# A change to a kernel

A Trainium2 kernel in Tile. Each change is traced through the code before it is run; then its result is given, and at the end why.

## The inputs

From the reference program:

~~~python
kernel_name = 'mk_recurrent_d2_jaxref_r4_040c70'
~~~

The reference program's inputs, by name, type and shape:

~~~text
L0_attn_x: float32 [1, 2048, 512]
L0_attn_Wk: float32 [512, 512]
L0_attn_Wv: float32 [512, 512]
L0_attn_Wr: float32 [512, 512]
L0_attn_Wo: float32 [512, 512]
L0_attn_tm_k: float32 [1, 1, 512]
L0_attn_tm_v: float32 [1, 1, 512]
L0_attn_tm_r: float32 [1, 1, 512]
L0_attn_time_decay: float32 [512]
L0_attn_time_first: float32 [512]
L0_attn_ln_g: float32 [512]
L0_attn_ln_b: float32 [512]
L0_ffn_gate_w: float32 [2, 512]
L0_ffn_w_gate: float32 [2, 2048, 512]
L0_ffn_w_up: float32 [2, 2048, 512]
L0_ffn_w_down: float32 [2, 512, 2048]
L1_attn_Wq_sem: float32 [512, 512]
L1_attn_Wk_sem: float32 [512, 128]
L1_attn_Wq_geo: float32 [512, 512]
L1_attn_Wk_geo: float32 [512, 128]
L1_attn_Wv: float32 [512, 256]
L1_attn_Wo: float32 [1024, 512]
L1_attn_logit_scale: float32 [16]
L1_ffn_shared_w1: float32 [2, 512, 352]
L1_ffn_shared_b1: float32 [2, 352]
L1_ffn_shared_w2: float32 [2, 352, 512]
L1_ffn_shared_b2: float32 [2, 512]
L1_ffn_routed_w1: float32 [16, 512, 352]
L1_ffn_routed_b1: float32 [16, 352]
L1_ffn_routed_w2: float32 [16, 352, 512]
L1_ffn_routed_b2: float32 [16, 512]
L1_ffn_centroids: float32 [16, 512]
L1_ffn_bias: float32 [16]
~~~

## The kernel

This version passes the check below. Parts that the changes do not touch are left out, as marked.

~~~python
from contextlib import ExitStack
import concourse.bass as bass
import concourse.tile as tile
from concourse import mybir
from concourse.masks import make_identity
from concourse._compat import with_exitstack
F32 = mybir.dt.float32
AF = mybir.ActivationFunctionType
ALU = mybir.AluOpType
AX = mybir.AxisListType
PSUM = bass.MemoryType.PSUM
P = 128
T = 2048
D = 512
NT = T // P
NC = D // P
TB = 512
NTB = T // TB
EPS = 1e-5
E0 = 2
FF = 2048
NQ = 4
FQ = FF // NQ
NFQ = FQ // P
RB = 256
NRB = T // RB
VEC = ("tm_k", "tm_v", "tm_r", "decay", "first", "ln_g", "ln_b")
H = 16
HKV = 4
DH = 32
DV = 64
MB = 64
LW = 256
REMOTE = T - LW
NBLK = REMOTE // MB
KP = 32
KA = KP + LW
MASKED = -1.0e9
PADDED = -2.0e9
FULL = (0, 14, 15)
ROPE_BASE = 10000.0
NR = 16
NS = 2
NE = NR + NS
KR = 4
F1 = 352
FCH = (128, 128, 96)
def bc(ap, axis, shape):
    return ap.unsqueeze(axis).to_broadcast(shape)
@with_exitstack
def tile_kernel(ctx: ExitStack, tc: tile.TileContext, a: dict):
    nc = tc.nc
    const = ctx.enter_context(tc.tile_pool(name="const", bufs=1))
    big = ctx.enter_context(tc.tile_pool(name="big", bufs=1))
    small = ctx.enter_context(tc.tile_pool(name="small", bufs=4))
    xres = big.tile([P, NT, D], F32, name="xres")
    acc = big.tile([P, NT, D], F32, name="acc")
    xT = big.tile([P, NC, T + 1], F32, name="xT")
    ident = const.tile([P, P], F32, name="ident")
    make_identity(nc, ident)
    eps = const.tile([P, 1], F32, name="eps")
    nc.vector.memset(eps, EPS)
    vecs = const.tile([P, len(VEC), NC], F32, name="vecs")
    nc.scalar.dma_start(out=vecs, in_=a["vecs"])
    gate0_w = const.tile([P, NC, E0], F32, name="gate0_w")
    nc.scalar.dma_start(out=gate0_w, in_=a["gate0"])
    cent = const.tile([P, NC, NR], F32, name="cent")
    nc.scalar.dma_start(out=cent, in_=a["cent"])
    rbias = const.tile([P, NR], F32, name="rbias")
    nc.scalar.dma_start(out=rbias, in_=a["rbias"].partition_broadcast(P))
    b1 = const.tile([P, NE, len(FCH)], F32, name="b1")
    nc.scalar.dma_start(out=b1, in_=a["b1"])
    wt0 = const.tile([P, NT, E0], F32, name="wt0")
    gall = const.tile([P, NT, 32], F32, name="gall")
    def vec(name, c):
        i = VEC.index(name)
        return vecs[:, i, c : c + 1]
    def norm_stats(src, n):
        mv = small.tile([P, n, 2], F32, tag=f"mv{n}", name="mv")
        for i in range(n):
            st = small.tile([P, 6], F32, tag="bnst", name="st")
            nc.vector.bn_stats(out=st, in_=src[:, i, :])
            nc.vector.bn_aggr(out=mv[:, i, :], in_=st)
        rstd = small.tile([P, n], F32, tag=f"rstd{n}", name="rstd")
        nc.scalar.activation(rstd, mv[:, :, 1], AF.Sqrt, bias=eps)
        nc.vector.reciprocal(out=rstd, in_=rstd)
        return mv, rstd
    def transposed(pool, src, dst):
        tp = pool.tile([P, NC, P], F32, tag="tp", name="tp")
        for c in range(NC):
            nc.tensor.transpose(tp[:, c, :], src[:, c * P : (c + 1) * P], ident)
        nc.scalar.copy(dst, tp)
    nc.vector.memset(xT[:, :, 0:1], 0.0)
    for i in range(0, NT, 4):
        nc.sync.dma_start(
            out=xres[:, i : i + 4, :],
            in_=a["x"][i * P : (i + 4) * P, :].rearrange("(n p) d -> p n d", p=P),
        )
    with tc.tile_pool(name="n0", bufs=3) as n0, tc.tile_pool(
        name="n0ps", bufs=3, space=PSUM
    ) as n0ps, tc.tile_pool(name="n0g", bufs=1, space=PSUM) as n0g:
        lg = n0g.tile([P, NT, E0], F32, name="lg")
        for i in range(0, NT, 4):
            mv, rstd = norm_stats(xres[:, i : i + 4, :], 4)
            for j in range(4):
                xn = n0.tile([P, D], F32, tag="xn", name="xn")
                nc.vector.tensor_scalar(
                    out=xn, in0=xres[:, i + j, :], scalar1=mv[:, j, 0:1],
                    scalar2=rstd[:, j : j + 1], op0=ALU.subtract, op1=ALU.mult,
                )
                t0 = 1 + (i + j) * P
# ... lines 112 to 117 left out
        m = n0.tile([P, NT], F32, tag="m", name="m")
        nc.vector.tensor_reduce(out=m, in_=lg, axis=AX.X, op=ALU.max)
        pr = n0.tile([P, NT, E0], F32, tag="pr", name="pr")
# ... lines 121 to 133 left out
    rwp = rw.enter_context(tc.tile_pool(name="rwkv_w", bufs=1))
    wk = rwp.tile([P, NC, D], F32, name="wk")
    wv = rwp.tile([P, NC, D], F32, name="wv")
    wr = rwp.tile([P, NC, D], F32, name="wr")
    wo = rwp.tile([P, NC, D], F32, name="wo")
    with tc.tile_pool(name="f0w", bufs=2) as f0w, tc.tile_pool(
        name="f0h", bufs=2
    ) as f0h, tc.tile_pool(name="f0s", bufs=3) as f0s, tc.tile_pool(
        name="f0ps", bufs=3, space=PSUM
    ) as f0ps, tc.tile_pool(name="f0y", bufs=2, space=PSUM) as f0y:
        def load0(e, q):
            wg = f0w.tile([P, NC, FQ], F32, tag="wg", name="wg")
            wu = f0w.tile([P, NC, FQ], F32, tag="wu", name="wu")
            wd = f0w.tile([P, NFQ, D], F32, tag="wd", name="wd")
            nc.sync.dma_start(out=wg, in_=a["w_gate"][e, q])
            nc.sync.dma_start(out=wu, in_=a["w_up"][e, q])
            nc.sync.dma_start(out=wd, in_=a["w_down"][e, q])
            return wg, wu, wd
        def hidden0(w, tb):
            wg, wu, _ = w
            cols = slice(1 + tb * TB, 1 + (tb + 1) * TB)
            hT = f0h.tile([P, NFQ, TB], F32, tag="hT", name="hT")
            for f in range(NFQ):
                pg = f0ps.tile([P, TB], F32, tag="pg", name="pg")
                pu = f0ps.tile([P, TB], F32, tag="pu", name="pu")
                for ps, w_ in ((pg, wg), (pu, wu)):
                    for c in range(NC):
                        nc.tensor.matmul(
                            out=ps, lhsT=w_[:, c, f * P : (f + 1) * P],
                            rhs=xT[:, c, cols], start=(c == 0), stop=(c == NC - 1),
                        )
                sg = f0s.tile([P, TB], F32, tag="sg", name="sg")
                nc.scalar.activation(sg, pg, AF.Silu)
                nc.vector.tensor_tensor(out=hT[:, f, :], in0=sg, in1=pu, op=ALU.mult)
            return hT
        def down0(w, e, q, tb, hT):
            for s in range(TB // P):
                t = tb * (TB // P) + s
                py = f0y.tile([P, D], F32, tag="py", name="py")
                for f in range(NFQ):
                    nc.tensor.matmul(
                        out=py, lhsT=hT[:, f, s * P : (s + 1) * P], rhs=w[2][:, f, :],
                        start=(f == 0), stop=(f == NFQ - 1),
                    )
                wt = wt0[:, t, e : e + 1]
                if e == 0 and q == 0:
                    nc.vector.tensor_scalar(
                        out=acc[:, t, :], in0=py, scalar1=wt, scalar2=None, op0=ALU.mult
                    )
                else:
                    nc.vector.scalar_tensor_tensor(
                        out=acc[:, t, :], in0=py, scalar=wt, in1=acc[:, t, :],
                        op0=ALU.mult, op1=ALU.add,
                    )
        pending = None
        for e in range(E0):
            for q in range(NQ):
                w = load0(e, q)
                for tb in range(NTB):
                    hT = hidden0(w, tb)
                    if pending is not None:
                        down0(*pending)
                    pending = (w, e, q, tb, hT)
        down0(*pending)
        for w_, n in ((wk, "Wk"), (wv, "Wv"), (wr, "Wr"), (wo, "Wo")):
            nc.sync.dma_start(out=w_, in_=a[n])
    with tc.tile_pool(name="rc", bufs=1) as rc, tc.tile_pool(
        name="rb", bufs=1
    ) as rb, tc.tile_pool(name="r1", bufs=1) as r1, tc.tile_pool(
        name="rps", bufs=1, space=PSUM
    ) as rps, tc.tile_pool(name="rtp", bufs=1, space=PSUM) as rtp:
        S4 = [P, NC, RB]
        ones = rc.tile([P, P], F32, name="ones")
        nc.vector.memset(ones, 1.0 / D)
        nge = rc.tile([P, NC], F32, name="nge")
        nc.scalar.activation(nge, vecs[:, VEC.index("decay"), :], AF.Exp)
        nc.vector.tensor_scalar(out=nge, in0=nge, scalar1=-1.0, scalar2=None, op0=ALU.mult)
        st_p = rc.tile([P, NC, RB + 1], F32, name="st_p")
        st_a = rc.tile([P, NC, RB + 1], F32, name="st_a")
        st_b = rc.tile([P, NC, RB + 1], F32, name="st_b")
# ... lines 214 to 216 left out
        for b in range(NRB):
            t0 = b * RB
            cur = xT[:, :, 1 + t0 : 1 + t0 + RB]
            prev = xT[:, :, t0 : t0 + RB]
            diff = rb.tile(S4, F32, tag="diff", name="diff")
            nc.gpsimd.tensor_tensor(out=diff, in0=cur, in1=prev, op=ALU.subtract)
            def mixed(tm, w_, tag):
                xm = rb.tile(S4, F32, tag="xm", bufs=2, name="xm")
                for c in range(NC):
                    nc.vector.scalar_tensor_tensor(
                        out=xm[:, c, :], in0=diff[:, c, :], scalar=vec(tm, c),
                        in1=prev[:, c, :], op0=ALU.mult, op1=ALU.add,
                    )
                ps = rps.tile(S4, F32, tag=tag, name=tag)
# ... lines 231 to 238 left out
            k = rb.tile(S4, F32, tag="k", bufs=2, name="k")
            nc.scalar.copy(k, pk)
            ku = r1.tile(S4, F32, tag="ku", name="ku")
# ... lines 242 to 244 left out
            v = rb.tile(S4, F32, tag="v", name="v")
            nc.scalar.copy(v, pv)
            pr = mixed("tm_r", wr, "pkr")
            r = rb.tile(S4, F32, tag="r", name="r")
# ... lines 249 to 259 left out
            ex = r1.tile([P, 4, NC, RB], F32, tag="ex", name="ex")
            e1, e2, f1, f2 = (ex[:, i] for i in range(4))
            qt = r1.tile(S4, F32, tag="qt", name="qt")
# ... lines 263 to 285 left out
            pm = rps.tile([P, RB], F32, tag="pm", name="pm")
# ... lines 287 to 292 left out
            pq = rps.tile([P, RB], F32, tag="pm", name="pq")
# ... lines 294 to 297 left out
            rs = rb.tile([P, RB], F32, tag="rs", name="rs")
# ... lines 299 to 301 left out
            for c in range(NC):
                nc.scalar.activation(
                    num[:, c, :], num[:, c, :], AF.Identity,
                    bias=vec("ln_b", c), scale=vec("ln_g", c),
                )
            y = rb.tile(S4, F32, tag="y", name="y")
            nc.gpsimd.tensor_tensor(out=y, in0=num, in1=r, op=ALU.mult)
            i0 = t0 // P
            n = RB // P
            nc.scalar.activation(acc[:, i0 : i0 + n, :], acc[:, i0 : i0 + n, :], AF.Silu)
            for s in range(n):
                po = rps.tile([P, D], F32, tag="po", name="po")
                for c in range(NC):
                    nc.tensor.matmul(
                        out=po, lhsT=y[:, c, s * P : (s + 1) * P], rhs=wo[:, c, :],
                        start=(c == 0), stop=(c == NC - 1),
                    )
                g = acc[:, i0 + s, :]
                nc.vector.tensor_tensor(out=g, in0=po, in1=g, op=ALU.mult)
                nc.gpsimd.tensor_tensor(
                    out=xres[:, i0 + s, :], in0=xres[:, i0 + s, :], in1=g, op=ALU.add
                )
            mv, rstd = norm_stats(xres[:, i0 : i0 + n, :], n)
            for s in range(n):
                nc.vector.tensor_scalar(
                    out=acc[:, i0 + s, :], in0=xres[:, i0 + s, :], scalar1=mv[:, s, 0:1],
                    scalar2=rstd[:, s : s + 1], op0=ALU.subtract, op1=ALU.mult,
                )
                transposed(rtp, acc[:, i0 + s, :], xT[:, :, t0 + s * P : t0 + (s + 1) * P])
    rw.close()
    aw = ctx.enter_context(tc.tile_pool(name="attn_w", bufs=1))
    wqs = aw.tile([P, NC, H * DH], F32, name="wqs")
    wqg = aw.tile([P, NC, H * DH], F32, name="wqg")
    woa = aw.tile([P, H * DV // P, D], F32, name="woa")
    kw = ExitStack()
    kwp = kw.enter_context(tc.tile_pool(name="attn_kw", bufs=1, side="right"))
    wks = kwp.tile([P, NC, HKV * DH], F32, name="wks")
    wkg = kwp.tile([P, NC, 3 * HKV * DH // 2], F32, name="wkg")
    wva = kwp.tile([P, NC, HKV * DV], F32, name="wva")
    with tc.tile_pool(name="rt", bufs=1) as rt, tc.tile_pool(
        name="rt2", bufs=2
    ) as rt2, tc.tile_pool(name="rtps", bufs=1, space=PSUM) as rtps, tc.tile_pool(
        name="rtps2", bufs=2, space=PSUM
    ) as rtps2:
        b2 = rt.tile([P, D], F32, name="b2")
        nc.sync.dma_start(out=b2, in_=a["b2"])
        gT = rt.tile([P, NT // 4, P], F32, name="gT")
        lower = rt.tile([P, NR, NR], F32, name="lower")
        nc.gpsimd.memset(lower, 1.0)
        nc.gpsimd.affine_select(
            out=lower, in_=lower, compare_op=ALU.is_gt, fill=0.0, base=0,
            pattern=[[1, NR], [-1, NR]], channel_multiplier=0,
        )
        ps = rtps.tile([P, NT, NR], F32, name="ps")
        for i in range(NT):
            for c in range(NC):
                nc.tensor.matmul(
                    out=ps[:, i, :], lhsT=xT[:, c, i * P : (i + 1) * P], rhs=cent[:, c, :],
                    start=(c == 0), stop=(c == NC - 1),
                )
        sc = rt.tile([P, NT, NR], F32, name="sc")
        nc.scalar.activation(sc, ps, AF.Sigmoid)
        nc.vector.tensor_tensor(out=sc, in0=sc, in1=bc(rbias, 1, [P, NT, NR]), op=ALU.add)
        rank = rt.tile([P, NT, NR], F32, name="rank")
        HT = NT // 4
        C4 = [P, HT, NR, NR]
        for j in range(0, NT, HT):
            s = sc[:, j : j + HT, :]
            other, own = bc(s, 2, C4), bc(s, 3, C4)
            cmp = rt2.tile(C4, F32, tag="cmp", name="cmp")
            tie = rt2.tile(C4, F32, tag="tie", name="tie")
            nc.vector.tensor_tensor(out=cmp, in0=other, in1=own, op=ALU.is_gt)
            nc.vector.tensor_tensor(out=tie, in0=other, in1=own, op=ALU.is_equal)
            nc.gpsimd.tensor_tensor(out=tie, in0=tie, in1=bc(lower, 1, C4), op=ALU.mult)
            nc.vector.tensor_tensor(out=cmp, in0=cmp, in1=tie, op=ALU.add)
            nc.vector.tensor_reduce(
                out=rank[:, j : j + HT, :], in_=cmp, axis=AX.X, op=ALU.add
            )
        nc.vector.memset(gall, 0.0)
        nc.vector.memset(gall[:, :, NR : NR + NS], 1.0)
        g = gall[:, :, 0:NR]
        nc.vector.tensor_scalar(out=g, in0=rank, scalar1=float(KR), scalar2=None, op0=ALU.is_lt)
        nc.vector.tensor_tensor(out=g, in0=g, in1=sc, op=ALU.mult)
        tot = rt.tile([P, NT], F32, name="tot")
        nc.vector.tensor_reduce(out=tot, in_=g, axis=AX.X, op=ALU.add)
        nc.vector.tensor_scalar(out=tot, in0=tot, scalar1=1e-8, scalar2=None, op0=ALU.max)
        nc.vector.reciprocal(out=tot, in_=tot)
        nc.vector.tensor_tensor(out=g, in0=g, in1=bc(tot, 2, [P, NT, NR]), op=ALU.mult)
        for j in range(NT // 4):
            tp = rtps2.tile([P, P], F32, tag="tp", name="tp")
            nc.tensor.transpose(
                tp, gall[:, 4 * j : 4 * j + 4, :].rearrange("p n e -> p (n e)"), ident
            )
            nc.scalar.copy(gT[:, j, :], tp)
        for i in range(NT):
            r0 = 32 * (i % 4)
            pb = rtps2.tile([P, D], F32, tag="pb", name="pb")
            nc.tensor.matmul(
                out=pb, lhsT=gT[r0 : r0 + 32, i // 4, :], rhs=b2[r0 : r0 + 32, :],
                start=True, stop=True,
            )
            nc.vector.tensor_tensor(out=acc[:, i, :], in0=pb, in1=acc[:, i, :], op=ALU.add)
    with tc.tile_pool(name="m1w", bufs=3) as m1w, tc.tile_pool(
        name="m1h", bufs=3
    ) as m1h, tc.tile_pool(name="m1ps", bufs=4, space=PSUM) as m1ps, tc.tile_pool(
        name="m1y", bufs=3, space=PSUM
    ) as m1y:
        def load1(e):
            w1 = m1w.tile([P, NC, F1], F32, tag="w1", name="w1")
            w2 = m1w.tile([P, len(FCH), D], F32, tag="w2", name="w2")
            nc.sync.dma_start(out=w1, in_=a["w1"][e])
            nc.sync.dma_start(out=w2, in_=a["w2"][e])
            return w1, w2
        def hidden1(w, e, tb):
            cols = slice(tb * TB, (tb + 1) * TB)
            hT = m1h.tile([P, len(FCH), TB], F32, tag="hT", name="hT")
            for f, n in enumerate(FCH):
                ph = m1ps.tile([P, TB], F32, tag="ph", name="ph")
                for c in range(NC):
                    nc.tensor.matmul(
                        out=ph[0:n, :], lhsT=w[0][:, c, f * P : f * P + n],
                        rhs=xT[:, c, cols], start=(c == 0), stop=(c == NC - 1),
                    )
                nc.scalar.activation(
                    hT[0:n, f, :], ph[0:n, :], AF.Relu, bias=b1[0:n, e, f : f + 1]
                )
            return hT
        def down1(w, e, tb, hT):
            for s in range(TB // P):
                t = tb * (TB // P) + s
                py = m1y.tile([P, D], F32, tag="py", name="py")
                for f, n in enumerate(FCH):
                    nc.tensor.matmul(
                        out=py, lhsT=hT[0:n, f, s * P : (s + 1) * P], rhs=w[1][0:n, f, :],
                        start=(f == 0), stop=(f == len(FCH) - 1),
                    )
                nc.vector.scalar_tensor_tensor(
                    out=acc[:, t, :], in0=py, scalar=gall[:, t, e : e + 1],
                    in1=acc[:, t, :], op0=ALU.mult, op1=ALU.add,
                )
        pending = None
        for e in range(NE):
            w = load1(e)
            for tb in range(NTB):
                hT = hidden1(w, e, tb)
                if pending is not None:
                    down1(*pending)
                pending = (w, e, tb, hT)
        down1(*pending)
# ... lines 451 to 453 left out
        ):
            nc.sync.dma_start(out=w_, in_=a[n])
    ak = ctx.enter_context(tc.tile_pool(name="attn_k", bufs=1))
    k_sem = ak.tile([P, HKV, KA], F32, name="k_sem")
    k_geo = ak.tile([P, 2, 2, KA], F32, name="k_geo")
    kd_sem = ak.tile([P, H, KP], F32, name="kd_sem")
    kd_geo = ak.tile([P, 2, H, KP], F32, name="kd_geo")
    v_pool = ak.tile([P, HKV, 4 * DV], F32, name="v_pool")
    v_loc = ak.tile([P, LW // P, HKV * DV], F32, name="v_loc")
    sm_sem = ak.tile([P, HKV, 4], F32, name="sm_sem")
    sm_geo = ak.tile([P, 2, 8], F32, name="sm_geo")
    m_pool = ak.tile([P, NT, KP], F32, name="m_pool")
    n_pool = ak.tile([P, NT, KP], F32, name="n_pool")
    with tc.tile_pool(name="kp", bufs=1) as kp, tc.tile_pool(
        name="kp2", bufs=2
    ) as kp2, tc.tile_pool(name="kps", bufs=2, space=PSUM) as kps:
        rep = kp.tile([P, 2, 2, P], F32, name="rep")
        nc.scalar.dma_start(out=rep, in_=a["rep"])
        rows = kp.tile([P, 12], F32, name="rows")
        nc.scalar.dma_start(out=rows, in_=a["rows"])
        ls = kp.tile([P, H], F32, name="ls")
        nc.scalar.dma_start(out=ls, in_=a["logit_scale"].partition_broadcast(P))
        nc.scalar.activation(ls, ls, AF.Exp)
        nc.vector.tensor_scalar(
            out=ls, in0=ls, scalar1=DH ** -0.5, scalar2=None, op0=ALU.mult
        )
        nc.vector.tensor_tensor(
            out=sm_sem, in0=ls.rearrange("p (g h) -> p g h", h=4),
            in1=bc(rows[:, 0:4], 1, [P, HKV, 4]), op=ALU.mult,
        )
        nc.vector.tensor_tensor(
            out=sm_geo, in0=ls.rearrange("p (g h) -> p g h", h=8),
            in1=bc(rows[:, 4:12], 1, [P, 2, 8]), op=ALU.mult,
        )
        nc.gpsimd.memset(m_pool, 1.0)
        nc.gpsimd.memset(n_pool, 0.0)
        for t_, fill in ((m_pool, 0.0), (n_pool, MASKED)):
            nc.gpsimd.affine_select(
                out=t_, in_=t_, compare_op=ALU.is_ge, fill=fill, base=1 - MB,
                pattern=[[P, NT], [-MB, KP]], channel_multiplier=1,
# ... lines 494 to 496 left out
        xp = kp.tile([P, NC, 4, KP], F32, name="xp")
# ... lines 498 to 509 left out
        pv = kps.tile([P, HKV * DV], F32, tag="ps", name="pv")
# ... lines 511 to 522 left out
        for j in range(LW // P):
            pl = kps.tile([P, HKV * DV], F32, tag="ps", name="pl")
# ... lines 525 to 531 left out
        wrep = kp.tile([P, NC, HKV, 4, DH], F32, name="wrep")
# ... lines 533 to 536 left out
        for g in range(HKV):
            pk = kps.tile([P, KA], F32, tag="ps", name="pk")
# ... lines 539 to 551 left out
        kg = kp.tile([P, KA], F32, name="kg")
        nc.vector.memset(kg[:, NBLK:KP], 0.0)
        HP = P // 2
        for tb in range(NTB):
            cols = slice(tb * TB, (tb + 1) * TB)
            cs = kp2.tile([P, TB], F32, tag="cs", name="cs")
            sn = kp2.tile([P, TB], F32, tag="sn", name="sn")
            nc.sync.dma_start(out=cs, in_=a["cos"][:, cols])
            nc.sync.dma_start(out=sn, in_=a["sin"][:, cols])
            for w0, tab in ((0, cs), (HP, sn)):
                pg = kps.tile([P, TB], F32, tag="ps", name="pg")
# ... lines 563 to 568 left out
            kr = kp2.tile([P, TB], F32, tag="kr", name="kr")
# ... lines 570 to 582 left out
        for p in range(2):
            for hf in range(2):
                pk = kps.tile([P, KA], F32, tag="ps", name="pk")
# ... lines 586 to 593 left out
    QB = 256
    with tc.tile_pool(name="aq", bufs=1) as aq, tc.tile_pool(
        name="aq2", bufs=2
    ) as aq2, tc.tile_pool(name="as", bufs=2) as as_, tc.tile_pool(
        name="af", bufs=1
    ) as af, tc.tile_pool(name="ps_q", bufs=2, space=PSUM) as ps_q, tc.tile_pool(
        name="ps_s", bufs=2, space=PSUM
    ) as ps_s, tc.tile_pool(name="ps_t", bufs=1, space=PSUM) as ps_t, tc.tile_pool(
        name="ps_o", bufs=1, space=PSUM
    ) as ps_o:
        m_loc = af.tile([P, KA], F32, name="m_loc")
        n_loc = af.tile([P, KA], F32, name="n_loc")
        def softmax(s, heads, keys, neg):
            sh = [P, heads, keys]
            nc.vector.tensor_tensor(out=s, in0=s, in1=bc(neg, 1, sh), op=ALU.add)
            mx = small.tile([P, heads], F32, tag=f"mx{heads}", name="mx")
            nc.vector.tensor_reduce(out=mx, in_=s, axis=AX.X, op=ALU.max)
            nc.vector.tensor_tensor(out=s, in0=s, in1=bc(mx, 2, sh), op=ALU.subtract)
            nc.scalar.activation(s, s, AF.Exp)
            nc.vector.tensor_reduce(out=mx, in_=s, axis=AX.X, op=ALU.add)
            nc.vector.reciprocal(out=mx, in_=mx)
            nc.vector.tensor_tensor(out=s, in0=s, in1=bc(mx, 2, sh), op=ALU.mult)
        def pooled_tile(i, qs, qg, u, oT):
            cols = slice(u * P, (u + 1) * P)
            ps = ps_s.tile([P, H, KP], F32, tag="ps", name="ps")
# ... lines 619 to 629 left out
            s = as_.tile([P, H, KP], F32, tag="s", name="s")
# ... lines 631 to 634 left out
            pt = ps_t.tile([P, HKV, P], F32, tag="pt", name="pt")
# ... lines 636 to 639 left out
            sT = as_.tile([P, HKV, P], F32, tag="sT", name="sT")
            nc.scalar.copy(sT, pt)
            po = ps_o.tile([P, 2 * HKV, P], F32, tag="po", name="po")
# ... lines 643 to 649 left out
        def full_tile(i, qs, qg, u, oT):
# ... lines 651 to 660 left out
            po = ps_o.tile([P, 2 * HKV, P], F32, tag="po", name="po")
            for g in range(HKV):
                qh = af.tile([P, 3, 4, P], F32, tag="qh", name="qh")
# ... lines 664 to 673 left out
                s = af.tile([P, 4, KA], F32, tag="s", name="s")
                for h in range(4):
                    ps = ps_s.tile([P, KA], F32, tag="ps", name="ps")
# ... lines 677 to 684 left out
                sp = af.tile([P, 4, KP], F32, tag="sp", name="sp")
                nc.gpsimd.tensor_copy(sp, s[:, :, 0:KP])
                pt = ps_t.tile([P, HKV, P], F32, tag="pt", name="pt")
                nc.tensor.transpose(pt[:, 0, :], sp.rearrange("p h k -> p (h k)"), ident)
                sT = as_.tile([P, P], F32, tag="spT", name="spT")
                nc.scalar.copy(sT, pt[:, 0, :])
                for h in range(4):
                    pl = ps_t.tile([P, LW // P, P], F32, tag="pt", name="pl")
# ... lines 693 to 695 left out
                    lT = as_.tile([P, LW // P, P], F32, tag="lT", name="lT")
# ... lines 697 to 709 left out
        for b in range(T // QB):
            tc0 = slice(b * QB, (b + 1) * QB)
            cs = aq2.tile([P, QB], F32, tag="cs", name="cs")
            sn = aq2.tile([P, QB], F32, tag="sn", name="sn")
# ... lines 714 to 717 left out
            qs = aq.tile([P, HKV, QB], F32, tag="qs", name="qs")
            for g in range(HKV):
                pq = ps_q.tile([P, QB], F32, tag="pq", name="pq")
# ... lines 721 to 726 left out
            qg = aq.tile([P, 2, 2, QB], F32, tag="qg", name="qg")
            for p in range(2):
                ab = []
                for hf in range(2):
                    pq = ps_q.tile([P, QB], F32, tag="pq", name="pq")
# ... lines 732 to 738 left out
                t1 = aq.tile([P, QB], F32, tag="t1", name="t1")
                t2 = aq.tile([P, QB], F32, tag="t2", name="t2")
# ... lines 741 to 750 left out
            for u in range(n):
                i = b * n + u
                oT = as_.tile([P, 2 * HKV, P], F32, tag="oT", name="oT")
                (full_tile if i in FULL else pooled_tile)(i, qs, qg, u, oT)
                pw = ps_q.tile([P, D], F32, tag="pw", bufs=1, name="pw")
# ... lines 756 to 764 left out
def _arrays(inp):
    import numpy as np
    def get(n):
        return np.asarray(inp[n])
    def kxn(w):
        k, n = w.shape
        return w.reshape(k // P, P, n).transpose(1, 0, 2)
    def cols(v):
        return v.reshape(NC, P).T
    def padded(v, n, axis):
        w = [(0, 0)] * v.ndim
        w[axis] = (0, n - v.shape[axis])
        return np.pad(v, w)
    o = {"x": get("L0_attn_x").reshape(T, D)}
    names = ("tm_k", "tm_v", "tm_r", "time_decay", "time_first", "ln_g", "ln_b")
    o["vecs"] = np.stack([cols(get("L0_attn_" + n).reshape(D)) for n in names], axis=1)
    for n in ("Wk", "Wv", "Wr", "Wo"):
        o[n] = kxn(get("L0_attn_" + n).T)
    o["gate0"] = kxn(get("L0_ffn_gate_w").T)
    for n in ("w_gate", "w_up"):
        w = get("L0_ffn_" + n).reshape(E0, NQ, FQ, NC, P)
        o[n] = w.transpose(0, 1, 4, 3, 2)
    w = get("L0_ffn_w_down").reshape(E0, D, NQ, NFQ, P)
    o["w_down"] = w.transpose(0, 2, 4, 3, 1)
    o["Wq_sem"] = kxn(get("L1_attn_Wq_sem"))
    w = get("L1_attn_Wq_geo").reshape(D, 2, 8, 2, DH // 2)
    o["Wq_geo"] = kxn(w.transpose(0, 1, 3, 2, 4).reshape(D, H * DH))
    o["Wk_sem"] = kxn(get("L1_attn_Wk_sem"))
    w = get("L1_attn_Wk_geo").reshape(D, HKV, 2, DH // 2).transpose(0, 2, 1, 3)
    w = w.reshape(D, HKV * DH)
    o["Wk_geo"] = kxn(np.concatenate([w, w[:, : HKV * DH // 2]], axis=1))
    o["Wv1"] = kxn(get("L1_attn_Wv"))
    o["Wo1"] = kxn(get("L1_attn_Wo"))
    o["logit_scale"] = get("L1_attn_logit_scale")
    def both(n):
        return np.concatenate([get("L1_ffn_routed_" + n), get("L1_ffn_shared_" + n)], axis=0)
    fp = P * len(FCH)
    o["w1"] = both("w1").reshape(NE, NC, P, F1).transpose(0, 2, 1, 3)
    o["w2"] = padded(both("w2"), fp, 1).reshape(NE, len(FCH), P, D).transpose(0, 2, 1, 3)
    o["b1"] = padded(both("b1"), fp, 1).reshape(NE, len(FCH), P).transpose(2, 0, 1)
    o["b2"] = np.tile(padded(both("b2"), 32, 0), (4, 1))
    o["cent"] = kxn(get("L1_ffn_centroids").T)
    o["rbias"] = get("L1_ffn_bias")
    half = DH // 2
    inv = (1.0 / ROPE_BASE ** (np.arange(0, DH, 2, dtype=np.float32) / DH)).astype(np.float32)
    ang = np.arange(T, dtype=np.float32)[None, :] * inv[:, None]
    o["cos"] = np.tile(np.cos(ang), (P // half, 1)).astype(np.float32)
    o["sin"] = np.tile(np.sin(ang), (P // half, 1)).astype(np.float32)
    r = np.arange(P)
    rep = np.zeros((P, 2, 2, P), np.float32)
    for p in range(2):
        for hf in range(2):
            rep[hf * 64 + (2 * p + r // 64) * half + r % half, p, hf, r] = 1.0
    o["rep"] = rep
    o["rows"] = np.concatenate(
        [r[:, None] // DH == np.arange(4), r[:, None] // half == np.arange(8)], axis=1
    ).astype(np.float32)
    return {n: np.ascontiguousarray(v) for n, v in o.items()}
def kernel(**inputs):
    import concourse.bacc as _bacc
    from concourse.bass_utils import run_bass_kernel_spmd as _run
    nc = _bacc.Bacc("TRN2", target_bir_lowering=False, num_devices=1)
    arrays, aps = {}, {}
    for name, v in _arrays(inputs).items():
        arrays[f"in_{name}_dram"] = v
        aps[name] = nc.dram_tensor(
            f"in_{name}_dram", v.shape, mybir.dt.from_np(v.dtype), kind="ExternalInput"
        ).ap()
    aps["out"] = nc.dram_tensor("out_0_dram", (T, D), F32, kind="ExternalOutput").ap()
    with tile.TileContext(nc) as tc:
        tile_kernel(tc, aps)
    res = _run(nc, [arrays], core_ids=[0])
    return res.results[0]["out_0_dram"].reshape(1, T, D)
~~~

## The check

Each version is built for the chip and then run in the instruction-level simulator with its race detector on. The run must end, and the outputs must be finite and agree with the reference within bounds. A version can fail by a data race, a semaphore race, a deadlock, NaN or inf, wrong values, a read of memory that it has not written, or a refusal by the build. The simulator fills memory that was never written with NaN and refuses most reads of bytes that still belong to an earlier tile. Tile gives a tile its slot at its first write; tiles of one tag take their slots in the order in which the code first writes them, while other ready work may be reordered; a deadlock over slots is found when the kernel is built.

## Change 1, to the kernel above

~~~diff
--- before.py
+++ after.py
@@ -5,6 +5,7 @@
 from concourse.masks import make_identity
 from concourse._compat import with_exitstack
 F32 = mybir.dt.float32
+I32 = mybir.dt.int32
 AF = mybir.ActivationFunctionType
 ALU = mybir.AluOpType
 AX = mybir.AxisListType
@@ -45,6 +46,11 @@
 KR = 4
 F1 = 352
 FCH = (128, 128, 96)
+NF1 = len(FCH)
+W1C = NC * F1
+W2C = NF1 * D
+WPC = W1C + W2C + NF1
+NRT = T * KR // P + NR
 def bc(ap, axis, shape):
     return ap.unsqueeze(axis).to_broadcast(shape)
 @with_exitstack
@@ -68,10 +74,12 @@
     nc.scalar.dma_start(out=cent, in_=a["cent"])
     rbias = const.tile([P, NR], F32, name="rbias")
     nc.scalar.dma_start(out=rbias, in_=a["rbias"].partition_broadcast(P))
-    b1 = const.tile([P, NE, len(FCH)], F32, name="b1")
-    nc.scalar.dma_start(out=b1, in_=a["b1"])
+    upper = const.tile([P, P], F32, name="upper")
+    nc.scalar.dma_start(out=upper, in_=a["upper"])
+    slot = const.tile([P, NT, KR], I32, name="slot")
+    gk = const.tile([P, NT, KR], F32, name="gk")
+    tile_e = const.tile([1, NRT], I32, name="tile_e")
     wt0 = const.tile([P, NT, E0], F32, name="wt0")
-    gall = const.tile([P, NT, 32], F32, name="gall")
     def vec(name, c):
         i = VEC.index(name)
         return vecs[:, i, c : c + 1]
@@ -338,20 +346,28 @@
     wks = kwp.tile([P, NC, HKV * DH], F32, name="wks")
     wkg = kwp.tile([P, NC, 3 * HKV * DH // 2], F32, name="wkg")
     wva = kwp.tile([P, NC, HKV * DV], F32, name="wva")
+    dram = ctx.enter_context(tc.tile_pool(name="rows", bufs=1, space=bass.MemoryType.DRAM))
+    xs = dram.tile([NRT * P, D], F32, name="xs")
+    ys = dram.tile([NRT * P, D], F32, name="ys")
     with tc.tile_pool(name="rt", bufs=1) as rt, tc.tile_pool(
         name="rt2", bufs=2
-    ) as rt2, tc.tile_pool(name="rtps", bufs=1, space=PSUM) as rtps, tc.tile_pool(
-        name="rtps2", bufs=2, space=PSUM
-    ) as rtps2:
-        b2 = rt.tile([P, D], F32, name="b2")
-        nc.sync.dma_start(out=b2, in_=a["b2"])
-        gT = rt.tile([P, NT // 4, P], F32, name="gT")
+    ) as rt2, tc.tile_pool(name="rtps", bufs=1, space=PSUM) as rtps:
         lower = rt.tile([P, NR, NR], F32, name="lower")
         nc.gpsimd.memset(lower, 1.0)
         nc.gpsimd.affine_select(
             out=lower, in_=lower, compare_op=ALU.is_gt, fill=0.0, base=0,
             pattern=[[1, NR], [-1, NR]], channel_multiplier=0,
         )
+        sums = rt.tile([P, P], F32, name="sums")
+        nc.vector.memset(sums, 1.0)
+        first = rt.tile([P, NR, NT], F32, name="first")
+        nc.vector.memset(first, 1.0)
+        nc.vector.memset(first[:, :, 0:1], 0.0)
+        steps = rt.tile([P, NT], F32, name="steps")
+        nc.scalar.dma_start(out=steps, in_=a["tile_no"][0:NT].partition_broadcast(P))
+        nc.vector.tensor_scalar(out=steps, in0=steps, scalar1=float(P), scalar2=None, op0=ALU.mult)
+        tno = rt.tile([1, NRT], F32, name="tno")
+        nc.scalar.dma_start(out=tno, in_=a["tile_no"].unsqueeze(0))
         ps = rtps.tile([P, NT, NR], F32, name="ps")
         for i in range(NT):
             for c in range(NC):
@@ -377,82 +393,207 @@
             nc.vector.tensor_reduce(
                 out=rank[:, j : j + HT, :], in_=cmp, axis=AX.X, op=ALU.add
             )
-        nc.vector.memset(gall, 0.0)
-        nc.vector.memset(gall[:, :, NR : NR + NS], 1.0)
-        g = gall[:, :, 0:NR]
-        nc.vector.tensor_scalar(out=g, in0=rank, scalar1=float(KR), scalar2=None, op0=ALU.is_lt)
-        nc.vector.tensor_tensor(out=g, in0=g, in1=sc, op=ALU.mult)
+        sel = rt.tile([P, NT, NR], F32, name="sel")
+        nc.vector.tensor_scalar(
+            out=sel, in0=rank, scalar1=float(KR), scalar2=None, op0=ALU.is_lt
+        )
+        within = rtps.tile([P, NT, NR], F32, name="within")
+        nc.tensor.matmul(
+            out=within.rearrange("p n e -> p (n e)"), lhsT=upper,
+            rhs=sel.rearrange("p n e -> p (n e)"), start=True, stop=True,
+        )
+        count = rtps.tile([P, NT, NR], F32, name="count")
+        nc.tensor.matmul(
+            out=count.rearrange("p n e -> p (n e)"), lhsT=sums,
+            rhs=sel.rearrange("p n e -> p (n e)"), start=True, stop=True,
+        )
+        cnt = rt.tile([P, NR, NT], F32, name="cnt")
+        nc.scalar.copy(cnt, count.rearrange("p n e -> p e n"))
+        run = rt.tile([P, NR, NT], F32, name="run")
+        nc.vector.tensor_tensor_scan(
+            out=run.rearrange("p e n -> p (e n)"), data0=first.rearrange("p e n -> p (e n)"),
+            data1=cnt.rearrange("p e n -> p (e n)"), initial=0.0, op0=ALU.mult, op1=ALU.add,
+        )
+        full = rt.tile([P, NR, NT], F32, name="full")
+        nc.vector.tensor_tensor(
+            out=full, in0=run[:, :, NT - 1 : NT].to_broadcast([P, NR, NT]),
+            in1=bc(steps, 1, [P, NR, NT]), op=ALU.is_gt,
+        )
+        ntl = rt.tile([P, NR], F32, name="ntl")
+        nc.vector.tensor_reduce(out=ntl, in_=full, axis=AX.X, op=ALU.add)
+        end = rt.tile([P, NR], F32, name="end")
+        nc.vector.tensor_tensor_scan(
+            out=end, data0=sums[:, 0:NR], data1=ntl, initial=0.0, op0=ALU.mult, op1=ALU.add
+        )
+        past = rt.tile([1, NRT, NR], F32, name="past")
+        nc.vector.tensor_tensor(
+            out=past, in0=bc(tno, 2, [1, NRT, NR]), in1=bc(end[0:1], 1, [1, NRT, NR]),
+            op=ALU.is_ge,
+        )
+        te = rt.tile([1, NRT], F32, name="te")
+        nc.vector.tensor_reduce(out=te, in_=past, axis=AX.X, op=ALU.add)
+        nc.vector.tensor_scalar(
+            out=tile_e, in0=te, scalar1=float(NR - 1), scalar2=None, op0=ALU.min
+        )
+        nc.vector.tensor_tensor(out=end, in0=end, in1=ntl, op=ALU.subtract)
+        nc.vector.tensor_tensor(out=run, in0=run, in1=cnt, op=ALU.subtract)
+        nc.vector.scalar_tensor_tensor(
+            out=run, in0=bc(end, 2, [P, NR, NT]), scalar=float(P), in1=run,
+            op0=ALU.mult, op1=ALU.add,
+        )
+        row = rt.tile([P, NT, NR], F32, name="row")
+        nc.vector.tensor_tensor(
+            out=row, in0=within, in1=run.rearrange("p e n -> p n e"), op=ALU.add
+        )
+        slf = rt.tile([P, NT, KR], F32, name="slf")
+        for k in range(KR):
+            for src, dst in ((row, slf), (sc, gk)):
+                one = rt2.tile([P, NT, NR], F32, tag="one", name="one")
+                nc.vector.scalar_tensor_tensor(
+                    out=one, in0=rank, scalar=float(k), in1=src,
+                    op0=ALU.is_equal, op1=ALU.mult,
+                )
+                nc.vector.tensor_reduce(out=dst[:, :, k], in_=one, axis=AX.X, op=ALU.add)
+        nc.vector.tensor_copy(slot, slf)
         tot = rt.tile([P, NT], F32, name="tot")
-        nc.vector.tensor_reduce(out=tot, in_=g, axis=AX.X, op=ALU.add)
+        nc.vector.tensor_reduce(out=tot, in_=gk, axis=AX.X, op=ALU.add)
         nc.vector.tensor_scalar(out=tot, in0=tot, scalar1=1e-8, scalar2=None, op0=ALU.max)
         nc.vector.reciprocal(out=tot, in_=tot)
-        nc.vector.tensor_tensor(out=g, in0=g, in1=bc(tot, 2, [P, NT, NR]), op=ALU.mult)
-        for j in range(NT // 4):
-            tp = rtps2.tile([P, P], F32, tag="tp", name="tp")
-            nc.tensor.transpose(
-                tp, gall[:, 4 * j : 4 * j + 4, :].rearrange("p n e -> p (n e)"), ident
-            )
-            nc.scalar.copy(gT[:, j, :], tp)
-        for i in range(NT):
-            r0 = 32 * (i % 4)
-            pb = rtps2.tile([P, D], F32, tag="pb", name="pb")
-            nc.tensor.matmul(
-                out=pb, lhsT=gT[r0 : r0 + 32, i // 4, :], rhs=b2[r0 : r0 + 32, :],
-                start=True, stop=True,
-            )
-            nc.vector.tensor_tensor(out=acc[:, i, :], in0=pb, in1=acc[:, i, :], op=ALU.add)
+        nc.vector.tensor_tensor(out=gk, in0=gk, in1=bc(tot, 2, [P, NT, KR]), op=ALU.mult)
+    for i in range(NT):
+        for k in range(KR):
+            ins = nc.gpsimd.indirect_dma_start(
+                out=xs, out_offset=bass.IndirectOffsetOnAxis(ap=slot[:, i, k : k + 1], axis=0),
+                in_=acc[:, i, :], in_offset=None,
+            )
+            tc.add_to_no_dep_group("rows_out", ins.ins)
     with tc.tile_pool(name="m1w", bufs=3) as m1w, tc.tile_pool(
-        name="m1h", bufs=3
-    ) as m1h, tc.tile_pool(name="m1ps", bufs=4, space=PSUM) as m1ps, tc.tile_pool(
+        name="m1t", bufs=2, space=PSUM
+    ) as m1t, tc.tile_pool(name="m1ps", bufs=3, space=PSUM) as m1ps, tc.tile_pool(
         name="m1y", bufs=3, space=PSUM
     ) as m1y:
+        UP, DOWN, BIAS = 0, W1C, W1C + W2C
         def load1(e):
-            w1 = m1w.tile([P, NC, F1], F32, tag="w1", name="w1")
-            w2 = m1w.tile([P, len(FCH), D], F32, tag="w2", name="w2")
-            nc.sync.dma_start(out=w1, in_=a["w1"][e])
-            nc.sync.dma_start(out=w2, in_=a["w2"][e])
-            return w1, w2
-        def hidden1(w, e, tb):
+            w = m1w.tile([P, WPC], F32, tag="w", name="w")
+            nc.sync.dma_start(out=w, in_=a["experts"][e])
+            return w
+        def up(w, f, n, c):
+            o = UP + c * F1 + f * P
+            return w[:, o : o + n]
+        def down(w, f, n):
+            return w[0:n, DOWN + f * D : DOWN + (f + 1) * D]
+        def relu(dst, src, w, f, n):
+            nc.scalar.activation(
+                dst, src, AF.Relu, bias=w[0:n, BIAS + f : BIAS + f + 1]
+            )
+        rows_of = tuple(n + (f == NF1 - 1) for f, n in enumerate(FCH))
+        last = FCH[-1]
+        sh = ExitStack()
+        m1h = sh.enter_context(tc.tile_pool(name="m1h", bufs=2))
+        ws = [load1(NR + s) for s in range(NS)]
+        def hidden_shared(tb):
             cols = slice(tb * TB, (tb + 1) * TB)
-            hT = m1h.tile([P, len(FCH), TB], F32, tag="hT", name="hT")
-            for f, n in enumerate(FCH):
-                ph = m1ps.tile([P, TB], F32, tag="ph", name="ph")
-                for c in range(NC):
-                    nc.tensor.matmul(
-                        out=ph[0:n, :], lhsT=w[0][:, c, f * P : f * P + n],
-                        rhs=xT[:, c, cols], start=(c == 0), stop=(c == NC - 1),
-                    )
-                nc.scalar.activation(
-                    hT[0:n, f, :], ph[0:n, :], AF.Relu, bias=b1[0:n, e, f : f + 1]
-                )
+            hT = m1h.tile([P, NS, NF1, TB], F32, tag="hT", name="hT")
+            nc.gpsimd.memset(hT[last : last + 1, :, NF1 - 1, :], 1.0)
+            for e, w in enumerate(ws):
+                for f, n in enumerate(FCH):
+                    ph = m1ps.tile([P, TB], F32, tag="ph", name="ph")
+                    for c in range(NC):
+                        nc.tensor.matmul(
+                            out=ph[0:n, :], lhsT=up(w, f, n, c), rhs=xT[:, c, cols],
+                            start=(c == 0), stop=(c == NC - 1),
+                        )
+                    relu(hT[0:n, e, f, :], ph[0:n, :], w, f, n)
             return hT
-        def down1(w, e, tb, hT):
+        def down_shared(tb, hT):
             for s in range(TB // P):
                 t = tb * (TB // P) + s
                 py = m1y.tile([P, D], F32, tag="py", name="py")
-                for f, n in enumerate(FCH):
-                    nc.tensor.matmul(
-                        out=py, lhsT=hT[0:n, f, s * P : (s + 1) * P], rhs=w[1][0:n, f, :],
-                        start=(f == 0), stop=(f == len(FCH) - 1),
-                    )
-                nc.vector.scalar_tensor_tensor(
-                    out=acc[:, t, :], in0=py, scalar=gall[:, t, e : e + 1],
-                    in1=acc[:, t, :], op0=ALU.mult, op1=ALU.add,
+                for e, w in enumerate(ws):
+                    for f, n in enumerate(rows_of):
+                        nc.tensor.matmul(
+                            out=py, lhsT=hT[0:n, e, f, s * P : (s + 1) * P],
+                            rhs=down(w, f, n), start=(e == 0 and f == 0),
+                            stop=(e == NS - 1 and f == NF1 - 1),
+                        )
+                nc.vector.tensor_tensor(
+                    out=acc[:, t, :], in0=py, in1=acc[:, t, :], op=ALU.add
                 )
         pending = None
-        for e in range(NE):
-            w = load1(e)
-            for tb in range(NTB):
-                hT = hidden1(w, e, tb)
-                if pending is not None:
-                    down1(*pending)
-                pending = (w, e, tb, hT)
-        down1(*pending)
+        for tb in range(NTB):
+            hT = hidden_shared(tb)
+            if pending is not None:
+                down_shared(*pending)
+            pending = (tb, hT)
+        down_shared(*pending)
+        sh.close()
+        rt_ = ExitStack()
+        m1f = rt_.enter_context(tc.tile_pool(name="m1f", bufs=1))
+        m1x = rt_.enter_context(tc.tile_pool(name="m1x", bufs=3))
+        hts = [m1f.tile([P, NF1, P], F32, name=f"ht{i}") for i in range(3)]
+        for h in hts:
+            nc.gpsimd.memset(h[last : last + 1, NF1 - 1, :], 1.0)
+        def hidden_rows(j):
+            e = nc.values_load(
+                tile_e[0:1, j : j + 1], engines=[mybir.EngineType.SP], min_val=0, max_val=NR - 1,
+                skip_runtime_bounds_check_because="it is a count of at most NR, cut at NR - 1",
+            )
+            w = m1w.tile([P, WPC], F32, tag="w", name="w")
+            nc.sync.dma_start(
+                out=w, in_=a["experts"][bass.ds(e, 1)].rearrange("e p n -> p (e n)")
+            )
+            x = m1x.tile([P, D], F32, tag="x", name="x")
+            nc.sync.dma_start(out=x, in_=xs[j * P : (j + 1) * P, :])
+            tp = m1t.tile([P, NC, P], F32, tag="tp", name="tp")
+            for c in range(NC):
+                nc.tensor.transpose(tp[:, c, :], x[:, c * P : (c + 1) * P], ident)
+            xg = m1x.tile([P, NC, P], F32, tag="xg", name="xg")
+            nc.scalar.copy(xg, tp)
+            ph = m1ps.tile([P, NF1, P], F32, tag="ph", name="ph")
+            hT = hts[j % len(hts)]
+            for f, n in enumerate(FCH):
+                for c in range(NC):
+                    nc.tensor.matmul(
+                        out=ph[0:n, f, :], lhsT=up(w, f, n, c), rhs=xg[:, c, :],
+                        start=(c == 0), stop=(c == NC - 1),
+                    )
+                relu(hT[0:n, f, :], ph[0:n, f, :], w, f, n)
+            return w, hT
+        def down_rows(j, w, hT):
+            py = m1y.tile([P, D], F32, tag="py", name="py")
+            for f, n in enumerate(rows_of):
+                nc.tensor.matmul(
+                    out=py, lhsT=hT[0:n, f, :], rhs=down(w, f, n),
+                    start=(f == 0), stop=(f == NF1 - 1),
+                )
+            y = m1x.tile([P, D], F32, tag="y", name="y")
+            nc.vector.tensor_copy(y, py)
+            nc.scalar.dma_start(out=ys[j * P : (j + 1) * P, :], in_=y)
+        pending = None
+        for j in range(NRT):
+            w, hT = hidden_rows(j)
+            if pending is not None:
+                down_rows(*pending)
+            pending = (j, w, hT)
+        down_rows(*pending)
+        rt_.close()
         for w_, n in (
             (wks, "Wk_sem"), (wkg, "Wk_geo"), (wva, "Wv1"),
             (wqs, "Wq_sem"), (wqg, "Wq_geo"), (woa, "Wo1"),
         ):
             nc.sync.dma_start(out=w_, in_=a[n])
+    with tc.tile_pool(name="yb", bufs=4) as yb:
+        for i in range(NT):
+            for k in range(KR):
+                y = yb.tile([P, D], F32, tag="y", name="y")
+                nc.gpsimd.indirect_dma_start(
+                    out=y, out_offset=None, in_=ys,
+                    in_offset=bass.IndirectOffsetOnAxis(ap=slot[:, i, k : k + 1], axis=0),
+                )
+                nc.vector.scalar_tensor_tensor(
+                    out=acc[:, i, :], in0=y, scalar=gk[:, i, k : k + 1], in1=acc[:, i, :],
+                    op0=ALU.mult, op1=ALU.add,
+                )
     ak = ctx.enter_context(tc.tile_pool(name="attn_k", bufs=1))
     k_sem = ak.tile([P, HKV, KA], F32, name="k_sem")
     k_geo = ak.tile([P, 2, 2, KA], F32, name="k_geo")
@@ -798,11 +939,14 @@
     o["logit_scale"] = get("L1_attn_logit_scale")
     def both(n):
         return np.concatenate([get("L1_ffn_routed_" + n), get("L1_ffn_shared_" + n)], axis=0)
-    fp = P * len(FCH)
-    o["w1"] = both("w1").reshape(NE, NC, P, F1).transpose(0, 2, 1, 3)
-    o["w2"] = padded(both("w2"), fp, 1).reshape(NE, len(FCH), P, D).transpose(0, 2, 1, 3)
-    o["b1"] = padded(both("b1"), fp, 1).reshape(NE, len(FCH), P).transpose(2, 0, 1)
-    o["b2"] = np.tile(padded(both("b2"), 32, 0), (4, 1))
+    fp = P * NF1
+    w1 = both("w1").reshape(NE, NC, P, F1).transpose(0, 2, 1, 3).reshape(NE, P, W1C)
+    w2 = np.concatenate([both("w2"), both("b2")[:, None, :]], axis=1)
+    w2 = padded(w2, fp, 1).reshape(NE, NF1, P, D).transpose(0, 2, 1, 3).reshape(NE, P, W2C)
+    b1 = padded(both("b1"), fp, 1).reshape(NE, NF1, P).transpose(0, 2, 1)
+    o["experts"] = np.concatenate([w1, w2, b1], axis=2)
+    o["upper"] = np.triu(np.ones((P, P), np.float32), 1)
+    o["tile_no"] = np.arange(NRT, dtype=np.float32)
     o["cent"] = kxn(get("L1_ffn_centroids").T)
     o["rbias"] = get("L1_ffn_bias")
     half = DH // 2
~~~

### Trace

1. Hunks in order.
- Constants: `W1C` = 4·352 = 1408, `W2C` = 3·512 = 1536, `WPC` = 2947, `NRT` = 2048·4/128 + 16 = 80.
- `const`: `b1` and `gall` go; `upper`, `slot` (int32), `gk`, `tile_e` arrive.
- DRAM pool `rows`: `xs`, `ys`, each [10240, 512] fp32; `b2`, `gT`, `rtps2` go; `sums`, `first`, `steps`, `tno` arrive.
- Routing: PSUM tiles `within`, `count`; SBUF `sel`, `cnt`, `run`, `full`, `ntl`, `end`, `past`, `te`, `row`, `slf`.
- 64 indirect scatters of `acc` into `xs`, in a no-dependency group.
- Expert phase: pools `m1w`, `m1t`, `m1ps`, `m1y`, `m1h`, `m1f`, `m1x`; shared experts dense, routed experts per 128-row tile.
- Pool `yb`: 64 gathers from `ys`, added into `acc`.
- `_arrays`: `experts`, `upper`, `tile_no`.

2. Routing arithmetic. `upper` = `np.triu(..., 1)` as lhsT gives out[m] = sum of `sel` over partitions below m, the exclusive count inside a token tile. `count` gives the tile total on every partition. The scan with `first` zero at n = 0 restarts per expert, so `run[:, e, 15]` is expert e's token count c_e. `full` compares c_e with 0, 128, …, 1920, so `ntl` = ceil(c_e/128). `end` is the inclusive sum; after the subtraction it is the first tile. `row` = 128·start + earlier tiles + `within`. Can a row exceed 10239? The c_e sum to 2048·4 = 8192, so the tiles number at most 64 + 15 = 79, below 80. The `lower` tie-break makes ranks distinct, so each `is_equal` picks one expert and the rows are unique.

3. Operand legality in routing. `within` and `count` are [128, 256] fp32, 1 KiB per partition, one bank each; `rtps` holds 3 banks. `row` takes one PSUM input (`within`) and one SBUF input, which respects the limit of one PSUM tensor input in the Trainium skill, "PSUM — Partial Sum Buffer". `past` reads `tno` and `end[0:1]`, both from partition 0, the same quadrant. `past` reads `end` before the in-place subtraction rewrites it, and Tile tracks that write-after-read on the tile. All index values are below 2^24, exact in fp32 before the int32 casts.

4. PSUM in the expert phase. `m1t` 2 × [128, 4, 128] fp32 = 2 banks; `m1ps` 3 × tag `ph` (2048 B and 1536 B, sized to the larger) = 3 banks; `m1y` 3 banks. Total 8 of 8. In `hidden_rows`, `ph[0:n, f, :]` puts three groups in one bank, but each group runs c = 0..3 to its `stop` before the next `start`, and a later start clears bits only, so finished sums stay readable.

5. SBUF per partition, shared phase. `big`: 32768 + 32768 + 4·2049·4 = 32784, about 96.0 KiB. `aw`: 8 + 8 + 16 = 32 KiB. `kwp`: 2 + 3 + 4 = 9 KiB. `m1w`: 3 × 11788 B = 34.5 KiB. `m1h`: 2 × 2·3·512·4 = 24 KiB. `const` and `small`: about 3 KiB. Sum about 199 KiB against about 208 usable, 9 KiB of margin. Routed phase: `m1h` is closed; `m1f` 4.5 KiB plus `m1x` 3 tags × 3 × 2 KiB = 18 KiB is smaller than 24 KiB, so it fits as well.

6. Slots of tag `w`. `ws` takes two of three; j = 0 takes the third; j = 1 needs a slot that `ws[0]` frees after `down_shared(3)`, which depends on no routed work. For j ≥ 3 the slot of j − 3 frees after `down_rows(j-3)`, written two trips earlier. `hts[j % 3]` is rewritten at j + 3, after `down_rows(j)` in program order. No cycle forms.

7. Bias row. `rows_of` = (128, 128, 97). Row 352 of the padded `w2` is `b2`, which lands in chunk 2, partition 96. `memset(hT[last : last + 1, ...], 1.0)` writes partition 96, a quadrant start, in SBUF, legal for GpSimd; `relu` writes only partitions 0..95 of chunk 2. The matmul reads 0..96, all written. Routed `b2` passes through `gk`, shared `b2` enters with weight 1, as in the old `gall` product.

8. Scatter source. The old code added `pb` to `acc` before the experts; now the scatters read `acc` as the normalised rows, the same data that `transposed` put into `xT`. `down_shared` then updates `acc[:, t, :]`, a write after the scatters' read of the same tile, which Tile tracks. The group `rows_out` is named for dropping edges among the scatters, whose real rows are disjoint by step 2. How the race detector treats these indirect writes to `xs`, the Trainium skill does not say.

9. Who writes `xs` before it is read? The only writer is the scatter `out=xs, out_offset=...slot[:, i, k : k + 1]`: 64 transfers × 128 rows = 8192 rows of 10240. No memset or fill DMA on `xs` is printed. The reader is `nc.sync.dma_start(out=x, in_=xs[j * P : (j + 1) * P, :])` for j = 0..79, whole tiles.
- j = 0: rows 0..127, all written if the first occupied expert has at least 128 tokens.
- Middle: at j = end_0 − 1, only c_0 mod 128 rows are written, for example c_0 = 500 leaves rows 500..511 blank.
- j = 79: rows 10112..10239, never written for any routing, since at most 79 tiles are used.
At least 2048 never-written rows are read on every schedule.

10. What does that read produce? The stated simulator behaviour is a NaN fill for memory never written and a refusal for bytes of an earlier tile. `xs` is the first tile of a fresh DRAM pool and has no earlier owner, so the DMA loads NaN into `x`. The NaN enters `nc.tensor.transpose(tp[:, c, :], x[...], ident)`, then `xg`, the `ph` matmuls, `relu`, `py`, `y` and `ys`.

11. Does it reach the output? Each blank row becomes one column of `xg` and of `ph`, and one partition of `py`; contraction runs over features, not rows. The gathers use the same `slot`, so they fetch only the 8192 real rows. If the transpose is pure movement, NaN stays in rows that are never gathered. If it is evaluated as a product with `ident`, NaN·0 spreads over the tile's real rows and into `acc`. The Trainium skill, "TensorE: Matmul & The Clock Gate", describes the transpose as a matmul against identity but does not settle NaN handling. Either way non-finite values flow through compute instructions on the way.

12. Remaining places. All 80 tiles of `ys` are written by `down_rows` before the gathers. `values_load` with `bass.ds(e, 1)` feeds a DMA on the sync queue, matching `engines=[SP]`, and `tile_e` is cut at 15, inside the 18 experts. The attention code that consumes `acc` is left out and is not judged.

13. Weighing. Space, banks, slots and index arithmetic close. A build refusal of the new calls (`indirect_dma_start`, `values_load`, `add_to_no_dep_group`) would come first but is not shown by any printed line. A race report among the scatters is only possible. The read of unwritten `xs` rows is certain. It could be reported as a read of unwritten memory, but the forecast is NaN turning up in `x` at the first partly filled tile.

Verdict before the run: it produces NaN or inf (chance of passing: 17 in 100).

### Result

The version produced NaN or inf.

~~~text
NonfiniteError: xs_4335 has 11264 nan elements, 17.1875%
~~~

## Trying a fix

Step 9 found it. In `xs_4335`, 11264 NaN at 17.1875% means 65536 elements, one [128, 512] tile of `xs` with 22 blank rows. A repair must give every row of `xs` a finite value before the scatters; one zero fill covers partial and unused tiles alike.

~~~diff
--- before.py
+++ after.py
@@ -353,4 +353,9 @@
         name="rt2", bufs=2
     ) as rt2, tc.tile_pool(name="rtps", bufs=1, space=PSUM) as rtps:
+        zero = rt.tile([P, D], F32, name="zero")
+        nc.vector.memset(zero, 0.0)
+        nc.sync.dma_start(
+            out=xs[:, :].rearrange("(n p) d -> p n d", p=P), in_=bc(zero, 1, [P, NRT, D])
+        )
         lower = rt.tile([P, NR, NR], F32, name="lower")
         nc.gpsimd.memset(lower, 1.0)
~~~

The fill writes all 10240 rows, so blank rows become zeros and their results are finite and never gathered. `zero` costs 2 KiB in `rt`, well inside the space of the routing phase. The fill stays outside `rows_out`, so its edge to the scatters should remain; the main risk is that only the first scatter keeps that edge. The repeated source, the scatters and `values_load` could still hide a second fault. Chance of passing: 66 in 100.

The patched version passed the check.

The check passed: no non-finite read of `xs`, and no race reported between the fill and the scatters, the forecast's main risk; the patched version was not run on a chip. The patch cures the fault. The scatters now wait for a write of 10240 rows. "must give every row of `xs` a finite value before the scatters" is too strong: only the 2048 rows that no scatter writes need a fill, and they need it before they are read.

## Why change 1 failed

The rule that decides is the check's own: memory never written is filled with NaN, and the outputs must be finite, as must here the rows of `xs` that the DMA into `x` reads. Before the change no such read existed: the experts took their rows from `xT`, every column of which `transposed` had written, so no padding rows were there to load.

Harm on a chip is not settled. The gathers use `slot` and fetch only real rows, and the `ph` and `py` matmuls do not sum over tokens. The transpose is a matmul against `ident` whose partitions are tokens, so stale non-finite bytes in a blank row could matter there.

The trace in hindsight. Steps 9 and 10 decided it and hold: whole tiles are read where only some rows were scattered, and a buffer with no earlier owner carries the NaN fill. The report names `xs` itself, likely at the load, not `x` as step 13 forecast, so the run does not show the flow through compute that steps 10 and 11 describe. The runs answer the doubts of steps 8 and 13: the build accepted the new calls, and the patched version keeps the group `rows_out` with no race report. Step 11's question about the transpose stays open. The left-out attention code of step 12 raised no failure in the patched version.

To carry over. When a change scatters rows by computed index into a padded DRAM buffer and reads it back in whole tiles, count rows written against rows read, and check that a fill covers the padding and is ordered before the read. A fill that also covers scattered rows must be ordered before the scatter as well.
